# A change to a kernel

A Trainium2 kernel in raw Bass. Each change is traced through the code before it is run; then its result is given, and at the end why.

## The inputs

From the reference program:

~~~python
kernel_name = 'mk_audio_tower_d2_tok_audfeat1024_r4_d2a8c1'
~~~

The reference program's inputs, by name, type and shape:

~~~text
x: float32 [8, 750, 128]
L0_tok_W: float32 [256, 256]
L0_tok_b: float32 [256]
L0_tok_gamma: float32 [256]
L0_tok_beta: float32 [256]
L0_attn_Wq: float32 [256, 1024]
L0_attn_Wk: float32 [256, 1024]
L0_attn_Wv: float32 [256, 1024]
L0_attn_Wo: float32 [1024, 256]
L0_attn_bo: float32 [256]
L0_ffn_router_w: float32 [256, 4]
L0_ffn_router_b: float32 [4]
L0_ffn_w1: float32 [4, 256, 1024]
L0_ffn_w3: float32 [4, 256, 1024]
L0_ffn_w2: float32 [4, 1024, 256]
L1_attn_phazor_real: float32 [256]
L1_attn_phazor_imag: float32 [256]
L1_attn_phazor_init_real: float32 [256]
L1_attn_phazor_init_imag: float32 [256]
L1_attn_last_conv_real: float32 [256]
L1_attn_last_conv_imag: float32 [256]
L1_ffn_w_gate: float32 [768, 256]
L1_ffn_w_up: float32 [768, 256]
L1_ffn_w_down: float32 [256, 768]
~~~

## The kernel

This version passes the check below. Parts that the changes do not touch are left out, as marked.

~~~python
from contextlib import ExitStack
import numpy as np
import concourse.bass as bass
from concourse import mybir
from concourse.alu_op_type import AluOpType as ALU
F32 = mybir.dt.float32
F32R = mybir.dt.float32r
BF16 = mybir.dt.bfloat16
ACT = mybir.ActivationFunctionType
AX_X = mybir.AxisListType.X
AX_XY = mybir.AxisListType.XY
P = 128
BATCH = 8
TIME, FREQ = 750, 128
PATCH = 16
TOK = -(-TIME // PATCH) * (FREQ // PATCH)
# ... lines 17 to 19 left out
HEADS, HEAD = 16, 64
INNER = HEADS * HEAD
PAIRS = HEADS // 2
EXPERTS, FFN = 4, 1024
QFFN, QBLOCK = 768, 32
TILES = -(-TOK // P)
TILE_ROWS = [min(P, TOK - P * i) for i in range(TILES)]
# ... lines 27 to 34 left out
    sb = lambda name, shape, dt=F32: ctx.enter_context(nc.sbuf_tensor(name, shape, dt))
# ... lines 36 to 46 left out
def attention_tables(nc, ctx):
    sb = lambda name, shape, dt=F32: ctx.enter_context(nc.sbuf_tensor(name, shape, dt))
    return {t.name: t for t in (
        sb("x_parts", [P, 2, 2, HALVES, TOK], F32R), sb("rope_sin", [P, TOK]), sb("attn_bo", [P, DIM]),
        sb("x_rows", [P, 2, TILES, ROW]), sb("mask", [P, 2, P], BF16), sb("ident_b", [P, 2, P], BF16),
# ... lines 52 to 54 left out
def tokens_in(nc, psum, a, consts, ident, vec, decay, first, weights, h0_rows, x_dram, tables, cos, made):
    ctx, sb, sem = scopes(nc, made)
    with ctx:
        T = TILES
# ... lines 59 to 81 left out
        (w_in, rows_in, tok_made, y_made, h_scaled, h_gained, h_made, x_made, x_turned, x_high, x_kept, w_high, w_low_dve,
         w_low_pool, step, decayed, rooted, prepared, cleared, tables_in) = (
            sem(f"tok_{n}") for n in
            "w_in rows_in tok_made y_made h_scaled h_gained h_made x_made x_turned x_high x_kept w_high w_low_dve "
            "w_low_pool step decayed rooted prepared cleared tables_in".split())
# ... lines 87 to 94 left out
        with nc.Block() as block:
# ... lines 96 to 127 left out
            def _(pe):
# ... lines 129 to 138 left out
                def turn(b):
# ... lines 140 to 143 left out
                    for c in range(HALVES):
                        for k in range(T):
                            n = TILE_ROWS[k]
                            last = pe.transpose(psum[:, 4 + 2 * u + c, P * k:P * k + n],
                                                x[0:n, u, k, P * c:P * (c + 1)], ident[0:n, 0:n])
# ... lines 149 to 211 left out
            def _(dve):
# ... lines 213 to 217 left out
                def first_turns():
# ... lines 219 to 231 left out
                    link(dve.reciprocal(c["inv"], c["size"]))
# ... lines 233 to 240 left out
                    link(dve.reciprocal(c["unit"], c["root"]))
# ... lines 242 to 251 left out
                    dve.tensor_copy(tables["before"][:], tables["before_f"][:])
# ... lines 253 to 255 left out
                def biased(b):
# ... lines 257 to 260 left out
                    dve.tensor_tensor(y[:, u, 0:2, :], tok_bank(b)[:, 0:2, :],
                                      per_col[:, 0:1, :].broadcast_to((P, 2, DIM)), ALU.add)
# ... lines 263 to 272 left out
                def inverse(i, b, free):
# ... lines 274 to 277 left out
                    link(dve.reciprocal(rstd[i][:, u, :], std[i][:, u, :]))
# ... lines 279 to 315 left out
            def _(pool):
                def affine(b):
                    t = h[:, b % 3, :, :]
                    wide = lambda i: per_col[:, i:i + 1, :].broadcast_to((P, T, DIM))
# ... lines 320 to 336 left out
TILE_SLOTS = 384
BLOCKS = TILE_SLOTS // P
CAPACITY = -(-TOKENS // TILE_SLOTS) * TILE_SLOTS
# ... lines 340 to 344 left out
ALL_TILES = BATCH * TILES
# ... lines 346 to 348 left out
def moe_const(t, name):
    at = 0
    for n, width in MOE_CONSTS.items():
        if n == name:
            return t[:, at:at + width]
        at += width
def token_rows(dram, b):
    at = b * TOK
    return (dram[at:at + 2 * P, :].rearrange("(k p) c -> p k c", p=P), dram[at + 2 * P:at + TOK, :])
RAW_CHUNKS, EARLY_CHUNKS = 4, 2
SHARED_COLS = 5 * TOK + 2 * (3 * P + TOK)
def attention(nc, psum, h0_rows, x_dram, weights, a, consts, ident, x_slots, h_rows, onehot, where, shared, raw_w, w_in,
              scattered, tables, made):
    ctx, sb, sem = scopes(nc, made)
    with ctx:
        T = TILES
        x, sin, bo, rows, mask, ident_b, _, _, w, bias, cm, ids, _, before, ones_b, base = (tables[n] for n in TABLES)
        wq, wk, wv = ([w.rearrange("p (c n) -> p c n", c=2) for w in weights[n]] for n in range(3))
        wo = [w.rearrange("p (c n) -> p c n", c=PAIRS) for w in weights[3]]
        v = [sb(f"v_{part}", [P, TILES, PAIRS, 3 * HEAD], F32R) for part in ("high", "low")]
        qk = [sb(f"qk_{part}", [P, 2, 2, TOK], F32R) for part in ("high", "low")]
        raw, swapped = (shared[:, 2 * TOK * i:2 * TOK * (i + 1)].rearrange("p (u n) -> p u n", u=2) for i in range(2))
        rotated = sb("rotated", [P, 2, TOK])
# ... lines 372 to 378 stand in the diff
        o = [sb(f"o_{part}", [P, PAIRS, TOK], F32R) for part in ("high", "low")]
        resid = sb("resid", [P, T, DIM])
        h = sb("attn_h", [P, T, DIM])
        xt = sb("router_x", [P, 2, TOK])
        holder = sb("holder", [P, 2 * PAIRS])
        stats = sb("row_stats", [P, T, 6])
        moments = sb("row_moments", [P, T, 2])
        std = sb("row_std", [P, T])
        rstd = sb("row_rstd", [P, T])
        shift = sb("row_shift", [P, T])
        odds = sb("odds", [P, 2, T, EXPERTS])
        top = sb("odds_top", [P, T])
        gt = sb("odds_gt", [P, T, EXPERTS, EXPERTS])
        eq = sb("odds_eq", [P, T, EXPERTS, EXPERTS])
        rank = sb("rank", [P, T, EXPERTS])
        chosen = sb("chosen", [P, 2, T, EXPERTS], BF16)
        total = sb("odds_total", [P, T])
        slot = sb("slot", [P, T, EXPERTS])
        slot_sum = sb("slot_sum", [P, T])
        slots = sb("slots", [P, 2, 2, T])
        slots_u = sb("slots_u", [P, 2, 2, T], mybir.dt.uint32)
        fill = sb("fill", [P, EXPERTS, CAPACITY // TILE_SLOTS])
        count = sb("tile_count", [P, EXPERTS])
        upto = sb("upto", [P, EXPERTS, EXPERTS])
        ends = sb("tile_ends", [P, EXPERTS])
        past = sb("past", [P, EXPERT_TILES, EXPERTS])
        owner = sb("owner", [P, EXPERT_TILES])
        start_of = sb("start_of", [P, EXPERT_TILES])
        place = sb("place", [P, 2, EXPERT_TILES])
        slots_cleared = sem("slots_cleared")
        (summed, std_made, rstd_made, x_made, x_turned, xt_kept, logits_made, odds_read, shifted, odds_made,
         chosen_made, prefix_made, prefix_read, gates_made, slots_made, bo_added, table_made, step_made, h_stored) = (
            sem(f"route_{n}") for n in
            "summed std_made rstd_made x_made x_turned xt_kept logits_made odds_read shifted odds_made "
            "chosen_made prefix_made prefix_read gates_made slots_made bo_added table_made step_made h_stored".split())
# ... lines 414 to 424 stand in the diff
        LAST = BATCH - 1
        ROUTE_X, ROUTE_LOGITS, ROUTE_PREFIX = (3, 4), 5, 7
        SCATTER_AT = {5: ((0, 0), (0, 1)), 7: ((1, 0),), 9: ((1, 1),), 11: ((2, 0),), 13: ((2, 1),)}
        LEAD = 3
        TILE_ORDER = (2, 0, 1)
        VALUE_ORDER = (2, 0, 1)
        three = ((0, 0), (0, 1), (1, 0))
        swap = [i ^ 1 for i in range(32)]
        def score_bank(par, it):
            if it == 2:
                return psum[0:TILE_ROWS[2], 2 + par, 0:TOK]
            return psum[:, par, P * it:P * it + P * (it + 1)]
        def both_scores(it):
            if it == 2:
                return psum[0:TILE_ROWS[2], 2:4, 0:TOK]
# ... lines 440 to 445 stand in the diff
        def values_bank(t, half):
            return psum[0:TILE_ROWS[t], 2 * t + half, :].rearrange("p (c k n) -> p c k n", c=4, k=2)
        def out_bank(b, t):
            at = ((0, 1, 2) if b == LAST else (6, 7, 6))[t]
            return psum[0:TILE_ROWS[t], at, 0:DIM]
        def turned_bank(b, c):
            return psum[:, (4 + c) if b == LAST else BANK_PROJ, 0:TOK]
        def logits(b):
            return psum[:, 3 if b == LAST else BANK_PROJ, 0:T * EXPERTS].rearrange("p (t e) -> p t e", e=EXPERTS)
        def prefix(b):
            return psum[:, BANK_O if b == LAST else BANK_PROJ, 0:(T + 1) * EXPERTS].rearrange("p (t e) -> p t e", e=EXPERTS)
        const = lambda name: moe_const(cm, name)
        with nc.Block(no_gpsimd_drain=True) as block:
            @block.sync
            def _(sp):
                for b in range(BATCH + 1):
                    if b:
                        sp.wait_ge(out_kept, T * b)
                    if b < BATCH:
                        many, few = token_rows(h0_rows, b)
                        sp.dma_start(resid[:, 0:2, :], many).then_inc(resid_in, 16)
# ... lines 467 to 489 left out
            def _(pe):
                pe.sem_inc(scores_made, CR_SCORES)
                pe.sem_inc(turned, CR_TURN)
                pe.sem_inc(mixed, CR_MIX)
                pe.wait_ge(cleared, CLEARED)
                def seventh_read(engine, b, c):
                    for at, cc in enumerate(ROUTE_X):
                        if cc == c:
                            engine.wait_ge(xt_kept, 2 * (b - 1) + at + 1)
# ... lines 499 to 502 left out
                def project(b, n):
# ... lines 504 to 508 left out
                    if n == 2 * LEAD and b:
                        pe.wait_ge(out_kept, T * (b - 1) + 2)
# ... lines 511 to 515 left out
                    for i, (hw, hx) in enumerate(three):
                        for half in range(2):
                            last = pe.matmul(psum[:, BANK_PROJ, 0:TOK], wqk[hw][:, half, P * c:P * (c + 1)],
                                             x[:, m % 2, hx, half, :], start=(i == half == 0),
                                             stop=(i == 2 and half == 1))
                    last.then_inc(proj_made, 1)
                def scores(b, c):
                    pe.wait_ge(exp_made, 16 * b + 2 * c + CR_EXP)
                    for it in range(TILES):
                        ni = TILE_ROWS[it]
                        for half in range(2):
                            for par in range(2):
                                r = slice(HEAD * par, HEAD * (par + 1))
                                pe.matmul(score_bank(par, it)[:, P * it:P * it + ni], ident_b[r, half, 0:ni],
                                          mask[r, half, 0:ni], start=(it != 1 and half == 0), stop=False,
                                          skip_group_check=True)
                    pe.wait_ge(qk_ready, 16 * b + 2 * c + 2 + CR_QK)
                    for it in TILE_ORDER:
                        ni = TILE_ROWS[it]
                        nj = P * it + ni
                        for i, (hq, hk) in enumerate(three):
                            for par in range(2):
                                r = slice(HEAD * par, HEAD * (par + 1))
                                last = pe.matmul(score_bank(par, it), qk[hq][r, c % 2, 0, P * it:P * it + ni],
                                                 qk[hk][r, c % 2, 1, 0:nj], start=False, stop=(i == 2),
                                                 skip_group_check=True)
# ... lines 542 to 548 stand in the diff
                        for it in range(j, TILES):
                            ni, nj = TILE_ROWS[it], TILE_ROWS[j]
                            at, src = col + P * (it - j), PROBS_AT[it] + P * j
# ... lines 552 to 561 stand in the diff
                    for j in range(TILES):
                        bank, col, n = probs_t(j)
                        nj = TILE_ROWS[j]
                        for i, (hv, hp) in enumerate(three):
                            last = pe.matmul(psum[:, BANK_O, P * j:TOK],
                                             v[hv][0:nj, j, c, HEAD * par:HEAD * par + P],
                                             pt[hp][0:nj, par, bank, col:col + n],
                                             start=(par == i == j == 0),
                                             stop=(par == 1 and i == 2 and j == TILES - 1))
                    last.then_inc(mixed, 1)
                def values(b, tiles):
                    for t in tiles:
                        for half in range(2):
                            for i, (hw, hx) in enumerate(three):
                                for c in range(2):
                                    last = pe.matmul(psum[0:TILE_ROWS[t], 2 * t + half, :],
                                                     x[:, b % 2, hx, c, P * t:P * t + TILE_ROWS[t]],
                                                     wv[hw][:, c, BANK * half:BANK * (half + 1)],
                                                     start=(i == c == 0), stop=(i == 2 and c == 1))
                            last.then_inc(v_made, 1)
                def output(b, t, pairs=range(PAIRS)):
                    n = TILE_ROWS[t]
                    for i, (hw, ho) in enumerate(three):
                        for c in pairs:
                            last = pe.matmul(out_bank(b, t), o[ho][:, c, P * t:P * t + n], wo[hw][:, c, :],
                                             start=(i == c == 0), stop=(i == 2 and c == PAIRS - 1),
                                             skip_group_check=True)
                    if pairs[-1] == PAIRS - 1:
                        last.then_inc(out_made, 1)
                def turn_rows(b, c):
                    pe.wait_ge(x_made, T * (b + 1))
                    for k in range(T):
                        n = TILE_ROWS[k]
                        last = pe.transpose(turned_bank(b, c)[:, P * k:P * k + n], rows[0:n, b % 2, k, P * c:P * (c + 1)],
                                            ident[0:n, 0:n])
# ... lines 597 to 622 left out
                def step(b, c, more):
# ... lines 624 to 629 left out
                    if c + 1 < PAIRS:
                        scores(b, c + 1)
                    elif more:
                        scores(b + 1, 0)
                    else:
                        pe.wait_ge(exp_made, 16 * BATCH + CR_EXP)
                        pe.wait_ge(o_ready, 8 * b + c + CR_O)
                        output(b, 0, range(c))
                        output(b, 1, range(c))
                    if b:
                        if more or ahead < 2 * PAIRS:
                            pe.wait_ge(raw_made, 16 * b + ahead + 1 + CR_RAW)
                        else:
                            pe.wait_ge(raw_made, 16 * (b + 1) + CR_RAW)
                        route(b - 1, c)
                    turn(b, 2 * c + 1)
                    mix(b, 2 * c)
                    if more or ahead < 2 * PAIRS:
                        project(b, ahead + 1)
                    elif c + 1 == PAIRS:
                        output(b, 2, range(c))
                    mix(b, 2 * c + 1)
                def begin(b):
                    pe.wait_ge(pt_ready, 16 * b + CR_PT)
                    values(b, (2,))
                    if b:
                        pe.wait_ge(o_ready, 8 * b + CR_O)
                        output(b - 1, 0)
                        pe.wait_ge(raw_made, 16 * b + 2 * LEAD + CR_RAW)
                        output(b - 1, 1)
                        pe.wait_ge(out_kept, T * (b - 1) + 1)
                        output(b - 1, 2)
                    if b >= 2:
                        pe.wait_ge(out_kept, T * (b - 1) + 2)
                        ahead_of(b - 2)
                    pe.wait_ge(exp_made, 16 * b + 2 + CR_EXP)
                    values(b, (0, 1))
                    pe.wait_ge(v_low, 6 * b + 2)
                for n in range(2 * LEAD):
                    project(0, n)
                scores(0, 0)
                for b in range(BATCH):
                    begin(b)
                    for c in range(PAIRS):
                        step(b, c, b < LAST)
                pe.wait_ge(o_ready, 8 * BATCH + CR_O)
                for t in range(T):
                    output(LAST, t, range(PAIRS - 1, PAIRS))
                pe.wait_ge(pt_ready, 16 * BATCH + CR_PT)
                turn_rows(LAST, 0)
                turn_rows(LAST, 1)
                logit(LAST)
                ahead_of(LAST)
            @block.scalar
            def _(act):
                act.sem_inc(exp_made, CR_EXP)
                act.sem_inc(raw_made, CR_RAW)
                def raw_copy(b, n):
                    act.wait_ge(proj_made, 16 * b + n + 1)
                    act.wait_ge(rot_made, 16 * b + n + 1)
                    act.activation(raw[:, n % 2, :], psum[:, BANK_PROJ, 0:TOK], ACT.Copy).then_inc(raw_made, 1)
                def qk_split(b, n):
                    c = n // 2
                    act.wait_ge(rot_made, 16 * b + n + 1 + CR_ROT)
                    act.wait_ge(scores_made, 16 * b + 2 * c - 2 + CR_SCORES)
                    act.activation(qk[0][:, c % 2, n % 2, :], rotated[:, n % 2, :], ACT.Copy).then_inc(qk_high, 1)
                def exps(b, h, tiles):
                    act.wait_ge(turned, 16 * b + h + 1)
                    for it in tiles:
                        act.wait_ge(max_made, 16 * b + 2 * (h // 2) + (1 if it == 2 else 2))
                        ni, at = TILE_ROWS[it], PROBS_AT[it]
                        last = act.activation(probs[0:ni, h % 2, at:at + P * it + ni], score_bank(h % 2, it),
                                              ACT.Exp, bias=neg_max[0:ni, h % 2, it:it + 1],
                                              accum_out=row_sum[0:ni, h % 2, it:it + 1])
                    if it == 1:
                        last.then_inc(exp_made, 1)
                def turned_high(b, h):
                    act.wait_ge(turned, 16 * b + h + 1 + CR_TURN)
                    act.wait_ge(mixed, 16 * b + h + 1)
# ... lines 709 to 715 stand in the diff
                    act.activation(std[:], moments[:, :, 1], ACT.Sqrt,
                                   bias=consts[:, EPS_LN:EPS_LN + 1]).then_inc(std_made, 1)
                def scale_rows(b, tiles):
                    act.wait_ge(rstd_made, b + 1)
                    if b >= 2:
                        act.wait_ge(scattered[b % 2], 32 * T * (b // 2))
                    for k in tiles:
                        n = TILE_ROWS[k]
                        act.activation(rows[0:n, b % 2, k, 0:DIM], h[0:n, k, :], ACT.Identity,
                                       scale=rstd[0:n, k:k + 1], bias=shift[0:n, k:k + 1]).then_inc(x_made, 1)
                def keep_turned(b, c):
                    act.wait_ge(x_turned, 2 * b + c + 1)
                    if b:
                        act.wait_ge(logits_made, b)
                    act.activation(xt[:, c, :], turned_bank(b, c), ACT.Copy).then_inc(xt_kept, 1)
                def odds_exp(b):
                    act.wait_ge(shifted, b + 1)
                    act.activation(odds[:, b % 2, :, :], odds[:, b % 2, :, :], ACT.Exp).then_inc(odds_made, 1)
                def begin(b):
                    for at, t in enumerate(VALUE_ORDER):
                        for half in range(2):
                            act.wait_ge(v_made, 6 * b + 2 * at + half + 1)
                            act.wait_ge(mixed, 16 * b + CR_MIX)
                            act.activation(padded(0, t, half), values_bank(t, half), ACT.Copy).then_inc(v_high, 1)
                        if b and at == 1:
# ... lines 741 to 822 left out
                for b in (LAST - 1, LAST):
                    scatter(b, [(k, j) for k in range(T) for j in range(2)])
                for u in range(2):
                    pool.wait_ge(scattered[u], 16 * T * BATCH)
            @block.vector
            def _(dve):
                dve.sem_inc(pt_ready, CR_PT)
                dve.sem_inc(o_ready, CR_O)
                dve.memset(row_sum[:], 1.0).then_inc(cleared, 1)
                dve.memset(psum[:, BANK_PT:BANK_PT + 2, 0:TOK], 0.0).then_inc(cleared, 1)
                dve.memset(neg_max[:], 0.0).then_inc(cleared, 1)
                dve.memset(moments[:], 1.0).then_inc(cleared, 1)
                dve.wait_ge(cleared, CLEARED)
                def swap_pairs(b, n):
                    dve.wait_ge(raw_made, 16 * b + n + 1 + CR_RAW)
                    dve.memset(holder[:, n % (2 * PAIRS):n % (2 * PAIRS) + 1], 0.0)
                    dve.stream_shuffle(swapped[:, n % 2, :], raw[:, n % 2, :], swap).then_inc(swap_made, 1)
                def maxima(b, c):
                    for it in TILE_ORDER:
                        ni = TILE_ROWS[it]
                        if it != 1:
                            dve.wait_ge(scores_made, 16 * b + 2 * c + (1 if it == 2 else 2) + CR_SCORES)
# ... lines 845 to 859 stand in the diff
                                      pt[0][:, h % 2, :, :].bitcast(F32), ALU.subtract).then_inc(pt_ready, 1)
                def out_low(b, c):
                    dve.wait_ge(o_high, 8 * b + c + 1)
                    dve.tensor_tensor(o[1][:, c, :], psum[:, BANK_O, 0:TOK],
                                      o[0][:, c, :].bitcast(F32), ALU.subtract).then_inc(o_ready, 1)
                done = [0]
                def link(ins):
                    done[0] += 1
                    ins.then_inc(step_made, 1)
                    dve.wait_ge(step_made, done[0])
                def add_bo(b):
                    dve.wait_ge(resid_in, 32 * (b + 1))
                    n = TILE_ROWS[2]
                    dve.tensor_tensor(resid[:, 0:2, :], resid[:, 0:2, :],
                                      bo[:].rearrange("p (o n) -> p o n", o=1).broadcast_to((P, 2, DIM)), ALU.add)
                    dve.tensor_tensor(resid[0:n, 2, :], resid[0:n, 2, :], bo[0:n, :], ALU.add).then_inc(bo_added, 1)
                def residual(b, t):
                    n = TILE_ROWS[t]
                    dve.wait_ge(out_made, T * b + t + 1)
                    if t == 0:
                        dve.wait_ge(bo_added, b + 1)
                        if b:
                            dve.wait_ge(h_stored, 32 * b)
                            dve.wait_ge(x_made, T * b)
                    dve.tensor_tensor(h[0:n, t, :], out_bank(b, t), resid[0:n, t, :], ALU.add).then_inc(out_kept, 1)
                def stat(b):
                    u = b % 2
                    dve.wait_ge(out_kept, T * (b + 1))
# ... lines 888 to 892 left out
                def inverse(b):
# ... lines 894 to 896 left out
                    link(dve.reciprocal(rstd[:], std[:]))
                    dve.scalar_tensor_tensor(shift[:], moments[:, :, 0], -1.0, rstd[:], ALU.mult, ALU.mult).then_inc(rstd_made, 1)
                per_tile = lambda x: x.rearrange("p (t o) -> p t o", o=1).broadcast_to((P, T, EXPERTS))
                to_all = lambda x: x.rearrange("p (o e) -> p o e", o=1).broadcast_to((P, T, EXPERTS))
# ... lines 901 to 908 left out
                def choose(b):
# ... lines 910 to 912 left out
                    mine = o.rearrange("p t (e o) -> p t e o", o=1).broadcast_to(four)
                    others = o.rearrange("p t (o e) -> p t o e", o=1).broadcast_to(four)
                    ties = const("ties").rearrange("p (o e f) -> p o e f", o=1, e=EXPERTS).broadcast_to(four)
# ... lines 916 to 926 left out
                    link(dve.reciprocal(total[:], total[:]))
# ... lines 928 to 942 left out
                def tile_table():
                    link(dve.tensor_tensor(ends[:], base[:], const("region"), ALU.subtract))
                    fills = (P, EXPERTS, CAPACITY // TILE_SLOTS)
                    link(dve.tensor_tensor(fill[:], ends[:].rearrange("p (e o) -> p e o", o=1).broadcast_to(fills),
                                           const("fills").rearrange("p (o f) -> p o f", o=1).broadcast_to(fills), ALU.is_gt))
                    link(dve.tensor_reduce(count[:], fill[:], AX_X, ALU.add))
                    square = (P, EXPERTS, EXPERTS)
                    link(dve.tensor_tensor(upto[:], count[:].rearrange("p (o f) -> p o f", o=1).broadcast_to(square),
# ... lines 951 to 953 left out
                    by_tile = lambda x: x.rearrange("p (t o) -> p t o", o=1).broadcast_to(table)
                    by_expert = lambda x: x.rearrange("p (o e) -> p o e", o=1).broadcast_to(table)
# ... lines 956 to 968 left out
                def begin(b):
                    for at, t in enumerate(VALUE_ORDER):
                        for half in range(2):
                            dve.wait_ge(v_high, 6 * b + 2 * at + half + 1)
                            dve.tensor_tensor(padded(1, t, half), values_bank(t, half),
                                              padded(0, t, half).bitcast(F32), ALU.subtract).then_inc(v_low, 1)
                        if b and at == 0:
                            add_bo(b - 1)
                            residual(b - 1, 0)
                            residual(b - 1, 1)
                            if b >= 2:
                                choose(b - 2)
                            residual(b - 1, 2)
                            stat(b - 1)
                            if b >= 2:
                                place_rows(b - 2)
                    if b:
                        inverse(b - 1)
                def step(b, c, more):
                    ahead = 2 * (c + LEAD)
                    projects = more or ahead < 2 * PAIRS
                    turned_low(b, 2 * c)
                    if projects:
                        swap_pairs(b, ahead)
                    if c + 1 < PAIRS:
                        maxima(b, c + 1)
                    elif more:
                        maxima(b + 1, 0)
                    if b and c == ROUTE_LOGITS:
                        weigh(b - 1)
                    turned_low(b, 2 * c + 1)
# ... lines 1000 to 1009 stand in the diff
                    if b == LAST and c == ROUTE_LOGITS - 1:
                        add_bo(b)
# ... lines 1012 to 1019 stand in the diff
                        step(b, c, b < LAST)
                for t in range(TILES):
                    residual(LAST, t)
                stat(LAST)
                inverse(LAST)
                weigh(LAST)
                choose(LAST)
                place_rows(LAST)
                dve.wait_ge(prefix_read, BATCH)
                tile_table()
                dve.wait_ge(table_made, 1)
def expert_tiles(nc, psum, a, x_slots, h_rows, onehot, where, raw, w_in, added, ident, vec, first, turn, feed, up_gate, down,
                 spent, made):
    ctx, sb, sem = scopes(nc, made)
    with ctx:
        RAW, RING = RAW_CHUNKS, CHUNKS
        xin = sb("slot_rows", [P, 2, BLOCKS, ROW])
        xt = [sb(f"slots_{part}", [P, 2, 2, TILE_SLOTS], F32R) for part in ("high", "low")]
        w = [sb(f"expert_w_{part}", [P, RING, CHUNK_COLS], F32R) for part in ("high", "low")]
        silu = sb("silu", [P, 2, TILE_SLOTS])
        act_f = sb("expert_act", [P, 2, TILE_SLOTS])
# ... lines 1041 to 1050 left out
        wq_step, wq_made, wq_turned, wq_high, wq_low = (
            sem(f"q_w_{n}") for n in ("step", "made", "turned", "high", "low"))
# ... lines 1053 to 1056 left out
        FIRST_TABLE = CHUNKS * (FIRST_GROUP + len(groups) + 1)
# ... lines 1058 to 1060 left out
        def group_view(n):
            at, apart, _ = groups[n]
            if apart == P:
                return wraw[:, at:at + GROUP * P].rearrange("p (k n) -> p k n", k=GROUP)
            off = at % DIM
            return wraw[:, at - off:at - off + GROUP * DIM].rearrange("p (k n) -> p k n", k=GROUP)[:, :, off:off + P]
# ... lines 1067 to 1074 left out
        (w_high, w_low, x_turned, x_high, x_low, up_made, silu_made, act_made, high_made, low_made, down_made, y_kept,
         picked_made, gate_made, ids_kept, doubled) = (
            sem(f"expert_{n}") for n in
            "w_high w_low x_turned x_high x_low up_made silu_made act_made high_made low_made down_made y_kept "
            "picked_made gate_made ids_kept doubled".split())
        AHEAD, TURN_AT, TURNED_AT, KEEP_AT, GATE_AT, LOAD_AT, ADD_AT = 4, (2, 4), (3, 5), 1, 2, 6, (2, 4, 6)[:BLOCKS]
        with nc.Block(no_gpsimd_drain=True) as block:
            @block.sync
            def _(sp):
# ... lines 1084 to 1087 left out
                def rows_of(i):
                    at = sp.value_load(where[0:1, 1, i:i + 1], min_val=0, max_val=EXPERTS * CAPACITY - TILE_SLOTS)
# ... lines 1090 to 1093 left out
                    sp.dma_start(xin[:, i % 2, :, :], x_slots[bass.ds(at, TILE_SLOTS), :]
                                 .rearrange("(k p) c -> p k c", p=P)).then_inc(x_in[i % 2], 16)
                rows_of(0)
                for i in range(N):
                    e = sp.value_load(where[0:1, 0, i:i + 1], min_val=0, max_val=EXPERTS - 1)
                    for f in range(CHUNKS):
# ... lines 1100 to 1107 left out
                        if f == LOAD_AT and i + 1 < N:
                            rows_of(i + 1)
            @block.tensor
            def _(pe):
                def turn(i, c):
# ... lines 1113 to 1118 left out
                    for k in range(BLOCKS):
                        last = pe.transpose(psum[:, BANK_TURN, P * k:P * (k + 1)], xin[:, i % 2, k, P * c:P * (c + 1)],
                                            ident[:])
                    last.then_inc(x_turned, 1)
                def up(g):
# ... lines 1124 to 1129 left out
                    for k in range(2):
                        for n, (hw, hx) in enumerate(three):
                            for c in range(2):
                                at = (2 * k + c) * P
                                last = pe.matmul(psum[:, 2 * k + g % 2, 0:TILE_SLOTS], w[hw][:, f, at:at + P],
# ... lines 1135 to 1147 left out
                def turn_weights(i, n):
                    pe.wait_ge(wq_made, n + 1)
                    pe.wait_ge(x_low, 2 * i + 4)
                    for k in range(GROUP):
                        last = pe.transpose(psum[:, BANK_TURN, P * k:P * (k + 1)], group_view(n)[:, k, :], ident[:])
# ... lines 1153 to 1171 left out
            def turned(i, c):
                return psum[:, BANK_TURN, 0:TILE_SLOTS], [x[:, i % 2, c, :] for x in xt]
            @block.scalar
            def _(act):
                def keep_high(i, c):
                    src, dst = turned(i, c)
# ... lines 1178 to 1217 left out
            def _(dve):
                def keep_low(i, c):
                    src, dst = turned(i, c)
# ... lines 1221 to 1230 left out
                def gates(i):
# ... lines 1232 to 1235 left out
                    dve.tensor_tensor(picked[:, i % 2, :, :], xin[:, i % 2, :, GATES_AT:GATES_AT + EXPERTS],
                                      onehot[:, i:i + 1, :].broadcast_to((P, BLOCKS, EXPERTS)),
# ... lines 1238 to 1247 left out
                split = lambda n: group_view(n).rearrange("p k (b q) -> p k b q", q=QBLOCK)
                per_block = lambda x: x.rearrange("p k (b o) -> p k b o", o=1).broadcast_to((P, GROUP, P // QBLOCK, QBLOCK))
                def measure_weights(n):
                    u = n % 2
                    dve.wait_ge(wq_in[n // 4], 16)
                    link(dve.tensor_reduce(wscale[:, u, :, :], split(n), AX_X, ALU.max, apply_absolute_value=True))
                    link(dve.tensor_scalar(wscale[:, u, :, :], wscale[:, u, :, :], 1.0 / WEIGHT_MAX, TINY, ALU.mult, ALU.max))
                    link(dve.reciprocal(winv[:, u, :, :], wscale[:, u, :, :]))
                def round_weights(n):
                    u = n % 2
                    link(dve.tensor_tensor(split(n), split(n), per_block(winv[:, u, :, :]), ALU.mult))
                    link(dve.tensor_scalar(group_view(n), group_view(n), MAGIC, MAGIC, ALU.add, ALU.subtract))
                    dve.tensor_tensor(split(n), split(n), per_block(wscale[:, u, :, :]), ALU.mult).then_inc(wq_made, 1)
# ... lines 1261 to 1287 left out
                for g in range(last_chunk):
# ... lines 1289 to 1312 left out
                    at = g - FIRST_TABLE
                    if at == 0:
                        follow(dve.tensor_copy(turn[:, :, :, 0], first[:]))
                    if 0 <= at < 2 * DOUBLINGS:
                        double_turns(at // 2, at % 2)
                    if 2 * DOUBLINGS <= at < 2 * DOUBLINGS + HALVES:
                        feeds(at - 2 * DOUBLINGS)
# ... lines 1320 to 1347 left out
def recurrence(nc, psum, norm, peaks, h_rows, late_rows, consts, ident, vec, decay, turn, feed, spent, made):
    ctx, sb, sem = scopes(nc, made)
    with ctx:
        T = TILES
# ... lines 1352 to 1371 left out
        (summed, std_made, rstd_made, x_made, x_turned, fed_re, fed_im, scanned, turned_back, join_made, join_kept,
         summed2, std2_made, rstd2_made, y_made, y_turned, norm_kept, peak_made, step, prepared) = (
            sem(f"rec_{n}") for n in
            "summed std_made rstd_made x_made x_turned fed_re fed_im scanned turned_back join_made join_kept "
            "summed2 std2_made rstd2_made y_made y_turned norm_kept peak_made step prepared".split())
# ... lines 1377 to 1380 left out
        with nc.Block() as block:
# ... lines 1382 to 1395 left out
            def _(pe):
                def turn_x(b):
# ... lines 1398 to 1401 left out
                    for c in range(HALVES):
                        for k in range(T):
                            n = TILE_ROWS[k]
                            last = pe.transpose(psum[:, BANK_X + c, P * k:P * k + n],
                                                x[0:n, u, k, P * c:P * (c + 1)], ident[0:n, 0:n])
                    last.then_inc(x_turned, 1)
                def join(b):
# ... lines 1409 to 1412 left out
                    for k in range(T):
                        n, at = TILE_ROWS[k], join_bank(b, k)
                        for c in range(HALVES):
                            for part in range(2):
                                pe.matmul(at[:, P * c:P * (c + 1)], state[:, u, part, c, P * k:P * k + n],
                                          (ident, minus)[part][:], start=(c == part == 0), stop=False,
                                          skip_group_check=True)
                        pe.matmul(at, ident[0:n, 0:n], h[0:n, b, k, :], start=False, stop=True,
                                  skip_group_check=True).then_inc(join_made, 1)
                def turn_y(b):
# ... lines 1423 to 1426 left out
                    for c in range(HALVES):
                        for k in range(T):
                            n = TILE_ROWS[k]
                            last = pe.transpose(psum[:, BANK_N + c, P * k:P * k + n],
                                                y[0:n, u, k, P * c:P * (c + 1)], ident[0:n, 0:n])
# ... lines 1432 to 1499 left out
            def _(dve):
# ... lines 1501 to 1513 left out
                def inverse(b):
# ... lines 1515 to 1518 left out
                    link(dve.reciprocal(rstd[:, u, :], std[:, u, :]))
# ... lines 1520 to 1526 left out
                def scan(b, k):
# ... lines 1528 to 1531 left out
                    for c in range(HALVES):
                        last = dve.tensor_tensor_scan(state[:, u, k, c, :], decay[:, c:c + 1].broadcast_to((P, TOK)),
# ... lines 1534 to 1543 left out
                def inverse2(b):
# ... lines 1545 to 1548 left out
                    link(dve.reciprocal(rstd2[:, u, :], std2[:, u, :]))
# ... lines 1550 to 1560 left out
                link(dve.tensor_scalar(minus[:], ident[:], -1.0, None, ALU.mult))
# ... lines 1562 to 1621 left out
def quantised_ffn(nc, psum, norm, up, peaks_x, a, consts, ident, up_gate, down, late_rows, out):
    ctx, sb, sem = scopes(nc)
    up_dram = nc.dram_tensor("up_spill", [P, QCHUNKS, TOKENS], F32, kind="Internal").ap()
    three = ((0, 0), (0, 1), (1, 0))
    with ctx:
# ... lines 1627 to 1645 left out
        late = sb("q_late", [P, 2, TILES, DIM])
# ... lines 1647 to 1656 left out
        (own_made, own_turned, top_made, top_spread, steps_made, step, q_made, high_made, low_made, made, kept, peaked, ranged,
         gate_scaled, sig_made, sig_ready, prod_made, act_scaled, up_rounded, out_made,
         p_made, p_high, p_low, down_made, result_made, prepared) = (
            sem(f"q_{n}") for n in
            "own_made own_turned top_made top_spread steps_made step q_made high_made low_made made kept peaked ranged "
            "gate_scaled sig_made sig_ready prod_made act_scaled up_rounded out_made "
            "p_made p_high p_low down_made result_made prepared".split())
# ... lines 1664 to 1667 left out
        CHUNKS_ALL = QCHUNKS * BATCH
        with nc.Block() as block:
            @block.sync
            def _(sp):
                def store(n):
                    u = n % 2
                    sp.wait_ge(result_made, TILES * (n + 1))
# ... lines 1675 to 1698 left out
            def _(pe):
                def share(n):
                    pe.wait_ge(own_made, n + 1)
                    pe.transpose(psum[0:1, BANK_PEAK, 0:P], own[:], ident[:]).then_inc(own_turned, 1)
# ... lines 1703 to 1705 left out
                def chunk(t):
                    n, j = t // QCHUNKS % BATCH, t % QCHUNKS
                    at = QFFN * (1 - t // CHUNKS_ALL) + P * j
                    if j % UNIT == 0 and t >= BANKS:
                        pe.wait_ge(kept, t // UNIT - 1)
                    for k, (hw, hx) in enumerate(three):
                        for c in range(HALVES):
                            last = pe.matmul(psum[:, j % BANKS, 0:TOK], up_gate[hw][:, c, at:at + P],
# ... lines 1714 to 1717 left out
                def product(n):
                    u = n % 2
                    if n >= 2:
                        pe.wait_ge(result_made, TILES * (n - 1))
                    for t in range(TILES):
                        rows = TILE_ROWS[t]
                        pe.wait_ge(p_low, n + 2 if n or t else 1)
                        for k, (hw, hx) in enumerate(three):
                            for c in range(QCHUNKS):
                                last = pe.matmul(psum[0:rows, TILES * u + t, 0:DIM],
# ... lines 1728 to 1745 left out
            def _(act):
# ... lines 1747 to 1770 left out
                def round_up(k):
                    if k >= UPS:
                        act.wait_ge(up_in[late_slot(k)], 16 * (k // UPS))
                    if k >= RING:
                        act.wait_ge(out_made, k - RING + 1)
# ... lines 1776 to 1780 left out
                def high_product(i):
                    n, lo, hi = pieces[i]
                    act.wait_ge(p_made, i + 1)
                    if n >= 2:
                        act.wait_ge(down_made, TILES * (n - 1))
# ... lines 1786 to 1811 left out
            def _(dve):
# ... lines 1813 to 1817 left out
                def measure(n, of, scale, inv, ready=None, times=None):
# ... lines 1819 to 1829 left out
                    ins = dve.reciprocal(inv, scale)
# ... lines 1831 to 1864 left out
                def multiply(k):
# ... lines 1866 to 1868 left out
                    dve.tensor_tensor(gate[:, :, t], gate_low[:, :, t], ints[:, k % RING, :, :], ALU.mult).then_inc(out_made, 1)
                def out_peak(k):
                    dve.wait_ge(out_made, k + 1)
# ... lines 1872 to 1885 left out
                def result(n):
                    u = n % 2
                    dve.wait_ge(late_in[u], 32 * (n // 2) + 32)
                    for t in range(TILES):
                        rows = TILE_ROWS[t]
                        dve.wait_ge(down_made, TILES * n + t + 1)
                        dve.scalar_tensor_tensor(late[0:rows, u, t, :], psum[0:rows, TILES * u + t, 0:DIM], S_OUT[0:rows, :],
# ... lines 1893 to 1930 left out
def audio_tower(nc, a, out):
    with ExitStack() as ctx:
        psum = ctx.enter_context(nc.psum_tensor("psum", [P, 8, BANK], F32))
# ... lines 1934 to 1939 left out
        where = ctx.enter_context(nc.sbuf_tensor("tile_where", [P, 2, EXPERT_TILES], mybir.dt.int32))
        ident = ctx.enter_context(nc.sbuf_tensor("ident", [P, P], F32))
# ... lines 1942 to 1947 left out
        with nc.Block() as block:
            @block.sync
            def _(sp):
                sp.dma_start(consts[:], a["c_columns"]).then_inc(const_in, 16)
                sp.dma_start(ident[:], a["c_ident"]).then_inc(const_in, 16)
# ... lines 1953 to 1961 left out
        with ExitStack() as attn:
# ... lines 1963 to 1967 left out
            tokens_in(nc, psum, a, consts, ident, vec, decay, first, weights, h0_rows, x_dram, tables,
                      shared[:, 4 * TOK:5 * TOK], front_sems)
            attention(nc, psum, h0_rows, x_dram, weights, a, consts, ident, x_slots, h_rows, onehot, where, shared,
# ... lines 1971 to 1979 left out
        with ExitStack() as moe:
            turn, feed = (moe.enter_context(nc.sbuf_tensor(f"recur_{n}", [P, 2, HALVES, TOK], F32)) for n in ("turn", "feed"))
            expert_sems, late_sems = [], []
            expert_tiles(nc, psum, a, x_slots, h_rows, onehot, where, raw_w, w_in, added, ident, vec, first, turn, feed, up_gate,
                         down, front_sems, expert_sems)
            early.close()
            recurrence(nc, psum, norm, peaks_x[:], h_rows, late_rows, consts, ident, vec, decay, turn, feed, expert_sems, late_sems)
        quantised_ffn(nc, psum, norm, ups, peaks_x[:], a, consts, ident, up_gate, down, late_rows, out)
def constants():
# ... lines 1989 to 1993 left out
    inv_freq = np.float32(1.0) / np.float32(10000.0) ** (np.arange(0, HEAD, 2, dtype=np.float32) / np.float32(HEAD))
    angle = np.arange(TOK, dtype=np.float32)[:, None] * inv_freq[None, :]
    pair = (np.arange(P) % HEAD) // 2
    sign = np.where(np.arange(P) % 2 == 0, -1.0, 1.0).astype(np.float32)[:, None]
    scale = np.float32(HEAD ** -0.25)
# ... lines 1999 to 2007 left out
    ids = (tile // TILES * TOK + tile % TILES * P + lane).astype(np.uint32).view(np.float32)
    slots = np.zeros((CAPACITY, ROW), np.float32)
    slots[:, ID_AT] = (TOKENS + np.arange(CAPACITY) % TILE_SLOTS).astype(np.uint32).view(np.float32)
    before = np.triu(np.ones((P, P), np.float32), 1)
    halves = lambda x: np.tile(x.reshape(2, HEAD, P).transpose(1, 0, 2), (2, 1, 1)).astype(np.float32)
# ... lines 2013 to 2044 left out
~~~

## The check

Each version is built for the chip and then run in the instruction-level simulator with its race detector on. The run must end, and the outputs must be finite and agree with the reference within bounds. A version can fail by a data race, a semaphore race, a deadlock, NaN or inf, wrong values, a read of memory that it has not written, or a refusal by the build. The simulator fills memory that was never written with NaN and refuses most reads of bytes that still belong to an earlier tile.

## Change 1, to the kernel above

~~~diff
--- before.py
+++ after.py
@@ -372,7 +372,8 @@
         cos = shared[:, 4 * TOK:5 * TOK]
         neg_max = sb("neg_max", [P, 2, 4])
         row_sum = sb("row_sum", [P, 2, 4])
-        inv_sum = sb("inv_sum", [P, 2, 4])
+        inv_sum = sb("inv_sum", [P, 2, TILES, P])
+        inv_rows = sb("inv_rows", [P, TOK])
         PROBS_AT = [0, P, 3 * P]
         probs = shared[:, 5 * TOK:SHARED_COLS].rearrange("p (u n) -> p u n", u=2)
         pt = [sb(f"pt_{part}", [P, 2, 2, TOK], F32R) for part in ("high", "low")]
@@ -414,11 +415,11 @@
         x_loaded = [sem(f"attn_x_loaded{u}") for u in range(2)]
         (resid_in, cleared, v_made, v_high, v_low, proj_made,
          raw_made, swap_made, rope_made, rot_made, qk_high, qk_ready, scores_made, max_made, exp_made,
-         inv_made, probs_scaled, turned, pt_high, pt_ready, mixed, o_high, o_ready, out_made, out_kept) = (
+         inv_made, inv_turned, inv_kept, o_scaled, turned, pt_high, pt_ready, mixed, o_high, o_ready, out_made, out_kept) = (
             sem(n) for n in
             "resid_in cleared v_made v_high v_low proj_made "
             "raw_made swap_made rope_made rot_made qk_high qk_ready scores_made max_made exp_made "
-            "inv_made probs_scaled turned pt_high pt_ready mixed o_high o_ready out_made out_kept".split())
+            "inv_made inv_turned inv_kept o_scaled turned pt_high pt_ready mixed o_high o_ready out_made out_kept".split())
         CR_RAW, CR_ROT, CR_SCORES, CR_EXP, CR_TURN, CR_PT, CR_MIX, CR_O, CR_QK = 1, 2, 4, 1, 2, 1, 2, 1, 2
         CLEARED = 6
         BANK_PROJ, BANK_O, BANK_PT = 7, 6, 4
@@ -440,6 +441,8 @@
             return psum[:, 0:2, P * it:P * it + P * (it + 1)]
         def probs_t(j):
             return (0, 0, TOK) if j == 0 else (1, 0, TOK - P) if j == 1 else (1, TOK - P, TOK - 2 * P)
+        def turned_inverse(it):
+            return psum[:, (BANK_PT, BANK_PT + 1, BANK_PROJ)[it], TOK:TOK + TILE_ROWS[it]]
         def padded(part, t, half):
             rows = v[part][0:TILE_ROWS[t], t, 4 * half:4 * half + 4, :]
             return rows.rearrange("p c (k n) -> p c k n", k=3)[:, :, 0:3:2, :]
@@ -542,7 +545,7 @@
                         if it != 0:
                             last.then_inc(scores_made, 1)
                 def turn(b, h):
-                    pe.wait_ge(probs_scaled, TILES * (16 * b + h + 1))
+                    pe.wait_ge(exp_made, 16 * b + h + 1 + CR_EXP)
                     pe.wait_ge(pt_ready, 16 * b + h + CR_PT)
                     for j in range(TILES):
                         bank, col, _ = probs_t(j)
@@ -552,10 +555,19 @@
                             last = pe.transpose(psum[0:nj, BANK_PT + bank, at:at + ni],
                                                 probs[0:ni, h % 2, src:src + nj], ident[0:ni, 0:ni])
                     last.then_inc(turned, 1)
+                def turn_inverse(b, c):
+                    pe.wait_ge(inv_made, 8 * b + c + 1)
+                    if 8 * b + c:
+                        pe.wait_ge(inv_kept, 2 * (8 * b + c))
+                    for it in range(TILES):
+                        ni = TILE_ROWS[it]
+                        last = pe.transpose(turned_inverse(it), inv_sum[0:ni, c % 2, it, :], ident[0:ni, 0:ni])
+                    last.then_inc(inv_turned, 1)
                 def mix(b, h):
                     c, par = h // 2, h % 2
                     pe.wait_ge(pt_ready, 16 * b + h + 1 + CR_PT)
                     if par == 0:
+                        turn_inverse(b, c)
                         pe.wait_ge(o_ready, 8 * b + c + CR_O)
                         if c == 0 and b:
                             pe.wait_ge(out_kept, T * b)
@@ -709,7 +721,7 @@
                     act.activation(pt[0][:, h % 2, :, :], psum[:, BANK_PT:BANK_PT + 2, 0:TOK],
                                    ACT.Copy).then_inc(pt_high, 1)
                 def out_high(b, c):
-                    act.wait_ge(mixed, 16 * b + 2 * c + 2 + CR_MIX)
+                    act.wait_ge(o_scaled, 8 * b + c + 1)
                     act.activation(o[0][:, c, :], psum[:, BANK_O, 0:TOK], ACT.Copy).then_inc(o_high, 1)
                 def deviation(b):
                     act.wait_ge(summed, T * (b + 1))
@@ -845,15 +857,20 @@
                         last = dve.tensor_reduce(neg_max[0:ni, :, it], both_scores(it), AX_X, ALU.max, negate=True)
                         if it != 0:
                             last.then_inc(max_made, 1)
-                def scale_probs(b, h):
-                    dve.wait_ge(exp_made, 16 * b + h + 1 + CR_EXP)
-                    dve.reciprocal(inv_sum[:, h % 2, 0:TILES], row_sum[:, h % 2, 0:TILES]).then_inc(inv_made, 1)
-                    dve.wait_ge(inv_made, 16 * b + h + 1)
-                    for it in range(TILES):
-                        ni, at = TILE_ROWS[it], PROBS_AT[it]
-                        rows_of = probs[0:ni, h % 2, at:at + P * it + ni]
-                        dve.tensor_scalar(rows_of, rows_of, inv_sum[0:ni, h % 2, it:it + 1], None,
-                                          ALU.mult).then_inc(probs_scaled, 1)
+                def inverses(b, c):
+                    dve.wait_ge(exp_made, 16 * b + 2 * c + 2 + CR_EXP)
+                    dve.reciprocal(inv_sum[:, c % 2, :, :].rearrange("p t (u n) -> p u t n", u=2),
+                                   row_sum[:, :, 0:TILES].rearrange("p u (t o) -> p u t o", o=1)
+                                   .broadcast_to((P, 2, TILES, HEAD))).then_inc(inv_made, 1)
+                def keep_inverse(b, c):
+                    dve.wait_ge(inv_turned, 8 * b + c + 1)
+                    dve.tensor_copy(inv_rows[:, 0:2 * P].rearrange("p (t n) -> p t n", t=2),
+                                    psum[:, BANK_PT:BANK_PT + 2, TOK:TOK + P]).then_inc(inv_kept, 1)
+                    dve.tensor_copy(inv_rows[:, 2 * P:TOK], turned_inverse(2)).then_inc(inv_kept, 1)
+                def scale_out(b, c):
+                    dve.wait_ge(inv_kept, 2 * (8 * b + c + 1))
+                    dve.wait_ge(mixed, 16 * b + 2 * c + 2 + CR_MIX)
+                    dve.tensor_tensor(psum[:, BANK_O, 0:TOK], psum[:, BANK_O, 0:TOK], inv_rows[:], ALU.mult).then_inc(o_scaled, 1)
                 def turned_low(b, h):
                     dve.wait_ge(pt_high, 16 * b + h + 1)
                     dve.tensor_tensor(pt[1][:, h % 2, :, :], psum[:, BANK_PT:BANK_PT + 2, 0:TOK],
@@ -1000,10 +1017,11 @@
                     if b == LAST and c == ROUTE_PREFIX:
                         place_rows(b - 1)
                     if more or c + 1 < PAIRS:
-                        scale_probs(b, 2 * c + 2)
-                        scale_probs(b, 2 * c + 3)
+                        inverses(b, c + 1)
+                    keep_inverse(b, c)
                     if projects:
                         swap_pairs(b, ahead + 1)
+                    scale_out(b, c)
                     out_low(b, c)
                     if b == LAST and c == ROUTE_LOGITS + 1:
                         choose(b - 1)
@@ -1012,8 +1030,7 @@
                 for n in range(2 * LEAD):
                     swap_pairs(0, n)
                 maxima(0, 0)
-                scale_probs(0, 0)
-                scale_probs(0, 1)
+                inverses(0, 0)
                 for b in range(BATCH):
                     begin(b)
                     for c in range(PAIRS):
~~~

### Trace

1. The hunks, in order.
- Allocation: `inv_sum` grows from [P,2,4] to [P,2,3,128] fp32 (32 to 3072 bytes per partition). `inv_rows` [P,376] is new (1504 bytes).
- Semaphores: `probs_scaled` goes; `inv_turned`, `inv_kept` and `o_scaled` come.
- `turned_inverse(it)`: banks 4, 5 and 7, columns 376:504, 376:504 and 376:496.
- `turn`: waits on `exp_made` instead of `probs_scaled`.
- `turn_inverse`: three PE transposes into banks 4, 5 and 7, called in `mix` for par 0.
- `out_high`: waits on `o_scaled` instead of `mixed`.
- DVE: `scale_probs` goes; `inverses`, `keep_inverse` and `scale_out` come.
- Call sites in the DVE step and prologue.

2. Shapes. TOK is 47*8 = 376 and TILE_ROWS is 128, 128, 120. The last column used is 503, within a bank of 512. A transpose of `inv_sum[0:ni, c % 2, it, :]` gives [128, ni], with partition 64u+d holding 1/row_sum of head u. `mix` places head par on partitions 64*par onward of bank 6, with query rows on the columns, so `inv_rows` lines up. The copies fill 0:256 as (2,128) and 256:376 as 120 columns. All 376 columns are written before `scale_out`.

3. Are the operands legal and initialised? The reciprocal covers 128 partitions and columns 0:3 of `row_sum`, whose rows 120:128 in tile 2 come from `dve.memset(row_sum[:], 1.0)`. Input and output are both u, t, n of (2,3,64). `scale_out` has one PSUM input and one SBUF input, and writes fp32 to PSUM. Nothing illegal shows.

4. Did removing `probs_scaled` expose `row_sum`? `exps(b, 2c+2)` overwrites `row_sum[:, 0]`, and `inverses(b, c)` must have read it. `inverses(b, c)` runs in DVE step c-1 (for c=0, b=0, in the prologue), and `maxima(b, c+1)` comes later on the same queue in step c. `exps` waits for that one's `max_made`. VectorE is strict FIFO and `max_made` is raised by the later op, so the read is over. For b=0, c=3: `inverses(0,3)` in step 2, `maxima(0,4)` in step 3. At the batch edge, `inverses(b,7)` is in step 6 and `maxima(b+1,0)` in step 7. It holds.

5. Is `inv_sum` reused too early? `inverses(b, c+1)` writes slot (c+1)%2, last read by `turn_inverse(b, c-1)`. `keep_inverse(b, c-1)` waited on `inv_turned` one DVE step before. Closed by that wait.

6. Does anything cycle? For (0,0), `turn_inverse` waits for `inv_made` 1, which the prologue gives, and skips `inv_kept`. For (0,3) it waits for `inv_made` 4, from DVE step 2, and `inv_kept` 6, from `keep_inverse(0,2)`. For (7,7) it waits for 64 and 126. In DVE step c, `inverses(c+1)` waits for exps 2c+3, which need `turned` raw 16b+2c+4, two of them credit: turns through 2c+1. PE issues `turn(b, 2c+1)` before `mix(b, 2c)`, so that comes first. `scale_out` needs mix 2c+1, which needs `turned_low(2c+1)`, already earlier on DVE. No cycle shows; parts of the ACT step are left out.

7. Who else uses banks 4 and 5 when `turn_inverse` writes them? PE order in the step is `turn(b, 2c+1)`, then `mix(b, 2c)`. Take b=0, c=0. `turn(0,1)` waits for `pt_ready` 1+CR_PT, writes banks 4 and 5, and sets `turned`. `mix(0,0)` waits for `pt_ready >= 0+0+1+1 = 2`. That is the same value `turn(0,1)` already waited for, so it passes at once. `turn_inverse(0,0)` waits for `inv_made` 1, long met. Its transposes into banks 4 and 5 then follow directly.

8. What does ACT do at that moment? `turned_high(0,1)` waits for `turned` 0+1+1+2 = 4, met when `turn(0,1)` completes, and for `mixed` 2, which is the credit alone. It then reads `psum[:, BANK_PT:BANK_PT + 2, 0:TOK]`. No wait in `turn_inverse` names `pt_high` or `pt_ready` for head 1. The columns are disjoint (0:376 against 376:504), but bank and partitions are the same. The Trainium skill's PSUM page says a TensorE write and a ScalarE or VectorE access to the same bank and quadrant at once raise `PSUM_COLLISION`, even at disjoint columns, and that the guard must be by bank. Nothing here is such a guard. `turned_low(0,1)` on DVE reads the same banks with the same lack of order.

9. Is it only the first trip? At b=3, c=4, `mix(3,8)` waits for `pt_ready` 48+8+1+1 = 58, as `turn(3,9)` did (48+9+1 = 58). `inv_kept` 56 concerns c=3. The reads by `turned_high(3,9)` stay free. At b=7, c=7 the values are 128 on both sides. The gap repeats in all 64 pairs.

10. Bank 7: after `mix(b, 2c)`, PE issues `project(b, ahead + 1)`, writing bank 7 columns 0:376. `keep_inverse` reads bank 7 columns 376:496 on DVE after `inv_turned`. Its completion is signalled by `inv_kept`, which PE next awaits only in `turn_inverse(b, c+1)`. Project's own waits are partly left out, but they were written before `inv_kept` existed and the diff adds none. DVE runs `keep_inverse` after `swap_pairs(ahead)` and before `swap_pairs(ahead+1)`, whose signal comes only after this projection, so no projection signal printed proves it over in time. This is a second unordered pair in one bank.

11. Could `keep_inverse` also meet the next step's writes in banks 4 and 5? `mix(b, 2c+1)` waits for `turned_low(2c+1)`, which precedes `keep_inverse` on DVE. `turn(b, 2c+2)` waits for `exp_made` and `pt_ready` for head 2c+1, neither of which follows `keep_inverse(b, c)`. Its place in the step is left out, but its printed waits do not cover the read.

12. Does bank 6 hold? `scale_out` waits for mix 2c+1, `out_high` waits for `o_scaled`, `out_low` waits for `o_high`, and the next par-0 mix waits for `o_ready` before its first matmul. The in-place multiply sits in a clean chain, and its values would be right.

13. Space: about 4.5 KiB more per partition. The other tables are left out, so no total can be formed. The same holds for the semaphore count.

14. Weighing. The arithmetic, the counts and the SBUF reuse hold. The fault met first is in step 0 of batch 0: PE transposes of the inverses into banks 4 and 5, unordered with ACT's read of those banks for head 1. The existing code keeps to bank granularity: `exps` waits for both maxima before reading a bank that tiles 0 and 1 share. The forecast is a PSUM bank conflict reported as a data race; the rest would give finite, correct values. The unseen space total is the main alternative.

Verdict before the run: it fails with a data race (chance of passing: 13 in 100).

### Result

The version failed with a data race.

~~~text
PsumBankConflict: PSUM bank conflict (core 0): PE WRITE(psum) and the earlier Activation READ(psum) both use PSUM bank 7, partitions 0-31, and nothing orders them: the earlier instruction is Activation instruction #103 and engine PE is only synchronized with Activation instructions through #102.
Prior Instruction I-7842 : ACT Activation wait:S[rot_made]>=7 out=[dt.float32@expert_raw_set:[[3400, 128], [1, 376]]] in=[dt.float32@psum_set+3584:[[4096, 128], [1, 376]], 0, 1, 0] func=ActivationFunctionType.Copy  update:S[raw_made]++1
Current Instruction I-1061 :  PE Matmult out=[dt.float32@psum_set+3960:[[4096, 128], [1, 120]]] in=[dt.float32@ident_set:[[128, 120], [1, 120]], dt.float32@inv_sum_set+256:[[768, 120], [1, 128]]] start_tensor_calc=True stop_tensor_calc=True is_transpose=True tile_size=(128, 128) tile_position=(0, 0)  update:S[inv_turned]++1
~~~

## Trying a fix

The Activation read is `raw_copy(0, 6)`: `rot_made` 7 is 16*0+6+1, and 3584 = 7*512 is bank 7. The PE write is tile 2 of `turn_inverse(0, 0)`: 3960 = 3584+376, `inv_sum` offset 256. `turned_inverse` with `BANK_PROJ` sets it off; only `inv_made` guards it, never `raw_made`. Disjoint columns do not separate one bank. The same slip stands in banks 4 and 5: the transposes pass `turned_high(b, 2c+1)` and `turned_low(b, 2c+1)`, while later `turn` and `values(b, (2,))` can meet `keep_inverse`. A repair must order both sides in each bank that the transposes write. Bank 6 after the second mix already has `o_ready` for its reuse; there the existing `pt_ready` wait clears banks 4 and 5, and `inv_kept` must guard their next writes.

~~~diff
--- before.py
+++ after.py
@@ -443,5 +443,5 @@
             return (0, 0, TOK) if j == 0 else (1, 0, TOK - P) if j == 1 else (1, TOK - P, TOK - 2 * P)
         def turned_inverse(it):
-            return psum[:, (BANK_PT, BANK_PT + 1, BANK_PROJ)[it], TOK:TOK + TILE_ROWS[it]]
+            return psum[:, (BANK_PT, BANK_PT + 1, BANK_O)[it], TOK:TOK + TILE_ROWS[it]]
         def padded(part, t, half):
             rows = v[part][0:TILE_ROWS[t], t, 4 * half:4 * half + 4, :]
@@ -548,4 +548,6 @@
                     pe.wait_ge(exp_made, 16 * b + h + 1 + CR_EXP)
                     pe.wait_ge(pt_ready, 16 * b + h + CR_PT)
+                    if b or h > 1:
+                        pe.wait_ge(inv_kept, 2 * (8 * b + h // 2))
                     for j in range(TILES):
                         bank, col, _ = probs_t(j)
@@ -558,6 +560,4 @@
                 def turn_inverse(b, c):
                     pe.wait_ge(inv_made, 8 * b + c + 1)
-                    if 8 * b + c:
-                        pe.wait_ge(inv_kept, 2 * (8 * b + c))
                     for it in range(TILES):
                         ni = TILE_ROWS[it]
@@ -568,5 +568,4 @@
                     pe.wait_ge(pt_ready, 16 * b + h + 1 + CR_PT)
                     if par == 0:
-                        turn_inverse(b, c)
                         pe.wait_ge(o_ready, 8 * b + c + CR_O)
                         if c == 0 and b:
@@ -582,4 +581,6 @@
                                              stop=(par == 1 and i == 2 and j == TILES - 1))
                     last.then_inc(mixed, 1)
+                    if par == 1:
+                        turn_inverse(b, c)
                 def values(b, tiles):
                     for t in tiles:
@@ -664,4 +665,6 @@
                 def begin(b):
                     pe.wait_ge(pt_ready, 16 * b + CR_PT)
+                    if b:
+                        pe.wait_ge(inv_kept, 16 * b)
                     values(b, (2,))
                     if b:
@@ -1017,6 +1020,4 @@
                     if b == LAST and c == ROUTE_PREFIX:
                         place_rows(b - 1)
-                    if more or c + 1 < PAIRS:
-                        inverses(b, c + 1)
                     keep_inverse(b, c)
                     if projects:
@@ -1024,4 +1025,6 @@
                     scale_out(b, c)
                     out_low(b, c)
+                    if more or c + 1 < PAIRS:
+                        inverses(b, c + 1)
                     if b == LAST and c == ROUTE_LOGITS + 1:
                         choose(b - 1)
~~~

Bank 7 is left alone. The transposes follow both mixes and head 2c+1's reads; `inv_kept` holds the next `turn` and `values`, and `o_ready` holds bank 6. A transpose after the last mix clears written-bits, not sums. Moving `inverses` behind `out_low` puts its own wait for the next pair's exponentials behind `keep_inverse` and `scale_out`, still before `maxima` releases `row_sum`. The build fitted. The main risk is a cycle through the left-out Activation order, or wrong values exposed later. Chance of passing: 77 in 100.

The patched version passed the check.

The check found no unordered pair in the patched version, which was not run on a chip. The patch cures the fault. No run tested the later `inverses` call alone, and its reason rests on the left-out Activation order. In the cause, "never `raw_made`" is false from batch 1: under `if b:` PE waits for copy `ahead`. "only `inv_made` guards it" leaves out the `pt_ready` wait in `mix`.

## Why change 1 failed

The rule, from the message and the PSUM page, is that two engines on one bank and quadrant must be ordered, even at disjoint columns. Before the change, `mix(b, 2c)` wrote bank 6 alone, under `o_ready`, so it needed no word of the projection copy in bank 7. The `raw_made` wait under `if b:` was enough for `route`, which batch 0 does not run.

Placing tile 2 in `BANK_O` removes the new bank 7 access altogether, a cure for this pair rather than a silencing.

A chip could be harmed: the page says an overlap raises `PSUM_COLLISION`, and colliding reads mostly return wrong data. Whether these two overlap in time is not run.

The trace in hindsight. The right outcome came mainly by another pair. Steps 7 to 9 decided it, with banks 4 and 5 against `turned_high`. Their counts hold (2, 58, 128), but the message does not report that pair, which is not run. The patched version issues those transposes after the second mix, whose `pt_ready` wait covers both reads, so it lacks that pair.

Step 14 is false in "The fault met first is": the reported pair is in bank 7. Step 10 reached bank 7 but paired `project` with `keep_inverse` and missed the Activation read; it rested partly on left-out waits. Moving tile 2 to bank 6 removes its pair too. Step 11's doubt, also partly on left-out lines, is met by the new `inv_kept` waits in `turn` and `begin`. The build got past the space and semaphore doubts.

To carry over. When a change puts a new TensorE write into spare columns of a PSUM bank in use, list every read and write of that bank, in the same quadrants, by each other engine, and find the wait that orders it before or after the new write, first with the batch 0 conditionals off.
